# A change to a kernel

A Trainium2 kernel in raw Bass. Each change is traced through the code before it is run; then its result is given, and at the end why.

## The inputs

The reference program's inputs, by name, type and shape:

~~~text
x: float32 [32, 32, 256]
itok_B_1_198: int32 [32]
itok_Bx257_0_4111: int32 [32, 257]
itok_B_37_3939: int32 [32]
L0_cond_weights: float32 [200, 32, 32]
L1_cond_Wq: float32 [256, 256]
L1_cond_Wk: float32 [128, 256]
L1_cond_Wv: float32 [128, 256]
L1_cond_Wo: float32 [256, 256]
L1_cond_q_norm_scale: float32 [32]
L1_cond_k_norm_scale: float32 [32]
L1_cond_k_blocks: float32 [4112, 4, 16, 32]
L1_cond_v_blocks: float32 [4112, 4, 16, 32]
~~~

## The kernel

This version passes the check below. Parts that the changes do not touch are left out, as marked.

~~~python
from contextlib import ExitStack
import numpy as np
import concourse.bass as bass
from concourse import mybir
P = 128
B, C, T = 32, 32, 256
S = 200
H, G, HD = 8, 4, 32
H2 = H // G
BLOCK, WINDOW, NBLK = 16, 128, 257
NPHYS = 16 * NBLK
THETA, EPS = 10000.0, 1e-06
SCALE = 256.0 ** -0.5
QB = P // C
NQ = B // QB
ROWS = B * C
QUAD = 32
MS = WINDOW // BLOCK
EN = 3
NE = EN * B
KEYS = (MS + EN) * BLOCK
TAIL = EN * BLOCK
BH = P // MS
UNITS = B // 2
HALF = 4
KV = 2 * G * HD
BROW = BLOCK * KV
NCH = 4
BIG = 8192.0
MASKED = 1e30
PI = float(np.float32(np.pi))
INV_2PI = float(np.float32(1 / (2 * np.pi)))
MAGIC = 1.5 * 2.0 ** 23
# ... lines 34 to 37 left out
ALU = mybir.AluOpType
ACT = mybir.ActivationFunctionType
X = mybir.AxisListType.X
def two_pi_parts():
    parts, rest = [], 2 * np.pi
    for _ in range(2):
        scale = 2.0 ** (11 - np.floor(np.log2(rest)))
        part = np.floor(rest * scale) / scale
        parts.append(float(part))
        rest -= part
    return parts + [float(np.float32(rest))]
CONST_COLS = {
# ... lines 50 to 70 left out
SPREAD_COLS = 3 * P
FIRST_CONSTS = 9
SECOND_CONSTS = 14
def const_slices():
    out, at = {}, 0
    for name, n in CONST_COLS.items():
        out[name] = slice(at, at + n)
        at += n
    return out, at
# ... lines 80 to 109 left out
def mask_constants():
    return np.zeros((1, 1), np.float32), np.zeros((1, 1), np.float32)
def build(nc, x, cond, kv_len, tables_len, cond_w, w_qkv, w_o, q_scale, k_scale, kv_rows,
# ... lines 113 to 115 left out
    tail_image = nc.dram_tensor("tail_image", (NE, BROW), F32, kind="Internal").ap()
    main_values = nc.dram_tensor("main_values", (B, WINDOW, G * HD), F32, kind="Internal").ap()
    tail_values = nc.dram_tensor("tail_values", (B, TAIL, G * HD), F32, kind="Internal").ap()
    with ExitStack() as ctx:
        def sb(name, shape, dt=F32):
            return ctx.enter_context(nc.sbuf_tensor(name, shape, dt))
        def sem(name):
            return ctx.enter_context(nc.semaphore(name))
        cst = sb("cst", [P, width - SPREAD_COLS])
        at_cst = {name: slice(w.start - SPREAD_COLS, w.stop - SPREAD_COLS) for name, w in where.items()}
        def const(name, rows=slice(0, P)):
            return cst[rows, at_cst[name]]
        ident = const("ident")
# ... lines 129 to 168 left out
        idx_dest = sb("idx_dest", [P, NQ], I32)
        kvu = sb("kvu", [P, UNITS])
        lo = sb("lo", [P, UNITS])
        hi = sb("hi", [P, UNITS])
        first_key = sb("first_key", [P, UNITS])
        middle = sb("middle", [P, UNITS])
        reach = sb("reach", [P, UNITS])
        mask = sb("mask", [P, UNITS, KEYS], BF16)
        away = mask[:, :, :].bitcast(F16)
        posf = sb("posf", [P, NQ])
# ... lines 179 to 181 left out
        w1p = sb("w1p", [P, 2, HD])
        wneg = sb("wneg", [P, 2, HD // 2])
        cosw = sb("cosw", [P, 2, NQ, HD])
        sinw = sb("sinw", [P, 2, NQ, HD])
        x1 = sb("x1", [P, NQ, T])
        x1T = sb("x1T", [P, NQ, 2, P])
        ssk = sb("ssk", [P, NQ, G])
        ssq = sb("ssq", [P, NQ, H])
        rk1 = sb("rk1", [P, HALF, G, HD])
        rk2 = sb("rk2", [P, HALF, G, HD])
        newkv = sb("newkv", [P, NQ, KV])
        q_cos = x_sb
        q_sin = sb("q_sin", [P, NQ, H * HD])
        q_scale_rows = sb("q_scale_rows", [P, UNITS, G])
        V1 = sb("V1", [P, B, G * HD])
        V2 = sb("V2", [P, B, G * HD])
        KT = sb("KT", [P, B, KEYS])
        QT = sb("QT", [P, B, H2, C])
        Sm = sb("Sm", [P, 2, G, KEYS])
        nmax = sb("nmax", [P, UNITS, G])
        esum = sb("esum", [P, UNITS, G])
        rsum = sb("rsum", [P, UNITS, G])
        Pm = sb("Pm", [P, 3, G, KEYS])
        PT2 = sb("PT2", [P, 2, G, P])
        def reused(t, at, shape):
            flat = t.rearrange("p b h t -> p (b h t)") if len(t.shape) == 4 else t
            n = int(np.prod(shape))
            names = "abc"[:len(shape)]
            return flat[:, at:at + n].rearrange(f"p ({' '.join(names)}) -> p {' '.join(names)}",
                                                **dict(zip(names, shape)))
        PT1 = reused(newkv[:, :, :].rearrange("p j n -> p (j n)"), 0, (2, G, P))
        oT = reused(newkv[:, :, :].rearrange("p j n -> p (j n)"), 2 * G * P, (2, H2, P))
        spread_kv = KT[0:B, 6:9, :].rearrange("p b k -> p (b k)")[:, 0:SPREAD_COLS]
        wsel = KT[0:B, 0:6, :].rearrange("p b k -> p (b k)")[:, 0:C * C]
        turned = KT[0:B, 9:15, :].rearrange("p b k -> p (b k)")[:, 0:C * C].rearrange("c (b d) -> c b d", b=B)
        beats, later = (reused(QT[:, :, :, :], k * NQ * NE // 2, (NQ * NE // 2,)).bitcast(F16).rearrange(
            "p (j n) -> p j n", j=NQ) for k in range(2))
        sqk = reused(Sm[:, :, :, :], 0, (NQ, G, HD))
        sqq = reused(Pm[:, :, :, :], 0, (NQ, H, HD))
        bank = [ctx.enter_context(nc.psum_tensor(f"bank{i}", [P, 512], F32)) for i in range(8)]
        def two_tiles(i):
            return bank[i][:, :].rearrange("p (j n) -> p j n", j=2)
# ... lines 224 to 226 left out
        ps_S = bank[0:4]
        ps_PT1, ps_PT2 = bank[4], bank[5]
        ps_oT = bank[6][:, 0:2 * P]
        ps_y = bank[7][:, 0:T]
        l_kvcol, l_spread, l_kvrow, l_condcol, l_cst1, l_cst2, l_cst3, l_wq, l_wkv, l_wo, l_scale = (
# ... lines 232 to 250 left out
        tail_values_here = sem("tail_values_here")
# ... lines 252 to 259 left out
        mask_done = sem("mask_done")
        pad_zero = sem("pad_zero")
        diag_done = sem("diag_done")
        entry_ps = sem("entry_ps")
# ... lines 264 to 279 left out
        q_rms_done = sem("q_rms_done")
        q_read = sem("q_read")
        qrow_done = sem("qrow_done")
        x1_ps = sem("x1_ps")
        x1_done = sem("x1_done")
        qt_ps = sem("qt_ps")
        qt_done = sem("qt_done")
        kt_ps = sem("kt_ps")
        kt_act = sem("kt_act")
        kt_dve = sem("kt_dve")
        s_ps = [sem(f"s_ps{g}") for g in range(G)]
        masked_done = sem("masked_done")
        exp_done = sem("exp_done")
        rsum_done = sem("rsum_done")
        norm_done = sem("norm_done")
        pt1_ps = sem("pt1_ps")
        pt2_ps = sem("pt2_ps")
        pt1_done = sem("pt1_done")
        pt2_done = sem("pt2_done")
        ot_ps = sem("ot_ps")
        ot_done = sem("ot_done")
        y_ps = sem("y_ps")
        y_done = sem("y_done")
        y_stored = sem("y_stored")
        def every_partition(row, n):
            return row.rearrange("(a n) -> a n", a=1).to_broadcast([P, n])
        def half(g):
            return slice(HALF * g, HALF * (g + 1))
        wqkv_rows = w_qkv.rearrange("(k p) n -> p k n", p=P)
        table_cells = tables_len.rearrange("b (n a) -> (b n) a", a=1)
        cache_blocks = kv_rows.rearrange("(n o) f -> n (o f)", o=BLOCK)
        image_rows = tail_image.rearrange("n (o f) -> (n o) f", f=KV)
        KT_ACT = (0, 2, 4, 6)
        def copy_keys(copy, n):
            o = BLOCK // 4 * (n % 4)
            if 4 <= n < 8:
                return copy(KT[:, :, WINDOW:].rearrange("p b (e o) -> p b e o", o=BLOCK)[:, :, :, o:o + 4],
                            bank[min(n, 7)][:, 0:4 * NE].rearrange("p (o b e) -> p b e o", o=4, e=EN))
            batches = slice(BH * (n // 8), BH * (n // 8 + 1))
            return copy(KT[:, batches, 0:WINDOW].rearrange("p b (s o) -> p b s o", o=BLOCK)[:, :, :, o:o + 4],
                        bank[min(n, 7)][:, :].rearrange("p (o b s) -> p b s o", o=4, s=MS))
        block = ctx.enter_context(nc.Block())
        @block.sync
        def _(sp):
            x_rows = x.rearrange("(j p) f -> p j f", p=P)
            sp.dma_start(kv_col[:, :], kv_len.rearrange("(b a) -> b a", a=1)).then_inc(l_kvcol, 16)
            sp.dma_start(spread_kv, consts[0:B, where["spread_kv"]]).then_inc(l_spread, 16)
            for g in range(2):
                sp.dma_start(x_sb[:, half(g), :], x_rows[:, half(g), :]).then_inc(l_x[g], 16)
            sp.dma_start(wqkv_sb[:, :, H * HD:], wqkv_rows[:, :, H * HD:]).then_inc(l_wkv, 16)
            sp.dma_start(wqkv_sb[:, :, 0:H * HD], wqkv_rows[:, :, 0:H * HD]).then_inc(l_wq, 16)
            sp.wait_ge(tails_here, 16)
            sp.dma_start(tail_image, KVt[0:NE, :]).then_inc(tails_stored, 16)
            sp.dma_start(wo_sb[:, :, :], w_o.rearrange("(k p) n -> p k n", p=P)).then_inc(l_wo, 16)
            def store_values(c):
                h, rows = c // 2, slice(64 * (c % 2), 64 * (c % 2 + 1))
                sp.wait_ge(mains_here[h], 16)
                sp.wait_ge(mains_again[h], 16)
                sp.dma_start(main_values[8 * c:8 * (c + 1)].rearrange("b (s o) d -> (b s) o d", o=BLOCK),
                             KVm[rows, h, :].rearrange("p (o f) -> p o f", f=KV)[:, :, G * HD:]
                             ).then_inc(values_stored[c], 16)
            def load_values(c):
                sp.wait_ge(values_stored[c], 16)
                sp.dma_start(V1[:, 8 * c:8 * (c + 1), :], main_values[8 * c:8 * (c + 1)].rearrange("b k d -> k b d")
                             ).then_inc(values_here[c], 16)
            sp.wait_ge(tails_again, 16)
            sp.dma_start(tail_values.rearrange("b (e o) d -> (b e) o d", o=BLOCK),
                         KVt[0:NE, :].rearrange("p (o f) -> p o f", f=KV)[:, :, G * HD:]
                         ).then_inc(tail_values_stored, 16)
            store_values(0)
            sp.wait_ge(tail_values_stored, 16)
            sp.wait_ge(pad_zero, 2)
            sp.dma_start(V2[0:TAIL, :, :], tail_values.rearrange("b k d -> k b d")).then_inc(tail_values_here, 16)
            load_values(0)
            store_values(1)
            store_values(2)
            load_values(1)
            store_values(3)
            load_values(2)
            load_values(3)
            out_rows = out.rearrange("(j p) f -> p j f", p=P)
            for q in range(NQ):
                sp.wait_ge(y_done, q + 1)
                sp.dma_start(out_rows[:, q, :], x1[:, q, :]).then_inc(y_stored, 16)
            sp.wait_ge(y_stored, 16 * NQ)
        @block.gpsimd
        def _(pool):
            def pick(i):
                return bass.IndirectOffsetOnAxis(ap=i, axis=0)
            pool.wait_ge(l_condcol, 16)
            pool.indirect_dma_start(wsel[:, :], None, cond_w, pick(cond_col[:, 0:1]),
                                    bounds_check=S - 1, oob_is_err=False).then_inc(wsel_here, 16)
            pool.wait_ge(idx_table_done, 1)
            pool.indirect_dma_start(blk_i[0:NE, 2:3], None, table_cells, pick(idx_table[0:NE, 2:3]),
                                    bounds_check=B * (NBLK + 1) - 1, oob_is_err=False).then_inc(blk_tail_here, 16)
            for h in range(2):
                pool.indirect_dma_start(blk_i[:, h:h + 1], None, table_cells, pick(idx_table[:, h:h + 1]),
                                        bounds_check=B * (NBLK + 1) - 1, oob_is_err=False).then_inc(blk_main_here, 16)
            pool.wait_ge(blk_tail_here, 16)
            pool.indirect_dma_start(KVt[0:NE, :], None, cache_blocks, pick(blk_i[0:NE, 2:3]),
                                    bounds_check=NPHYS - 1, oob_is_err=False).then_inc(tails_here, 16)
            pool.wait_ge(blk_main_here, 32)
            pool.wait_ge(tails_here, 16)
            for h in range(2):
                pool.indirect_dma_start(KVm[:, h, :], None, cache_blocks, pick(blk_i[:, h:h + 1]),
                                        bounds_check=NPHYS - 1, oob_is_err=False).then_inc(mains_here[h], 16)
            pool.wait_ge(idx_dest_done, 1)
            pool.wait_ge(tails_stored, 16)
            for j in range(NQ):
                if j % HALF == 0:
                    pool.wait_ge(newk_done, j // HALF + 1)
                if j % 2 == 0:
                    pool.wait_ge(newv_done, j // 2 + 1)
                pool.indirect_dma_start(image_rows, pick(idx_dest[:, j:j + 1]), newkv[:, j, :], None,
                                        bounds_check=NE * BLOCK - 1, oob_is_err=False).then_inc(new_stored, 16)
            pool.wait_ge(new_stored, 16 * NQ)
            pool.wait_ge(idx_rep_done, 1)
            pool.indirect_dma_start(KVt[0:NE, :], None, tail_image, pick(idx_rep[0:NE, 2:3]),
                                    bounds_check=NE - 1, oob_is_err=False).then_inc(tails_again, 16)
            pool.wait_ge(mains_here[0], 16)
            pool.indirect_dma_start(KVm[:, 0, :], None, tail_image, pick(idx_rep[:, 0:1]),
                                    bounds_check=NE - 1, oob_is_err=False).then_inc(mains_again[0], 16)
            pool.wait_ge(mains_here[1], 16)
            pool.indirect_dma_start(KVm[:, 1, :], None, tail_image, pick(idx_rep[:, 1:2]),
                                    bounds_check=NE - 1, oob_is_err=False).then_inc(mains_again[1], 16)
            for u in range(UNITS):
                pool.wait_ge(rsum_done, u + 1)
                nc.gpsimd.tensor_tensor(
                    Pm[:, u % 3, :, :], Pm[:, u % 3, :, :],
                    rsum[:, u, :].rearrange("p (g a) -> p g a", a=1).to_broadcast([P, G, KEYS]),
                    ALU.mult).then_inc(norm_done, 1)
        @block.scalar
        def _(act):
            sizes = list(CONST_COLS.values())
            lead, first, second = (sum(sizes[:n]) for n in (1, FIRST_CONSTS, SECOND_CONSTS))
            act.dma_start(cond_col[:, :], cond.rearrange("(b a) -> b a", a=1)).then_inc(l_condcol, 16)
            act.dma_start(cst[:, 0:first - lead], consts[:, lead:first]).then_inc(l_cst1, 16)
            act.dma_start(kv_row[:, :], every_partition(kv_len, B)).then_inc(l_kvrow, 16)
            act.dma_start(cst[:, first - lead:second - lead], consts[:, first:second]).then_inc(l_cst2, 16)
            act.dma_start(cst[:, second - lead:], consts[:, second:]).then_inc(l_cst3, 16)
            act.dma_start(nscale[:, 0, :], every_partition(q_scale, HD)).then_inc(l_scale, 16)
            act.dma_start(nscale[:, 1, :], every_partition(k_scale, HD)).then_inc(l_scale, 16)
            act_steps = [0]
            def act_step(ins):
                act_steps[0] += 1
                ins.then_inc(act_own, 1)
            def act_sync():
                act.wait_ge(act_own, act_steps[0])
            nc.scalar.memzero(PT2[:, :, :, :].rearrange("p s g m -> p (s g m)")).then_inc(pad_zero, 1)
            nc.scalar.memzero(V2[:, :, :].rearrange("p b d -> p (b d)")).then_inc(pad_zero, 1)
            act.wait_ge(l_kvrow, 16)
            act.wait_ge(l_cst1, 16)
            plus, minus = (const("magic")[:, k:k + 1] for k in range(2))
            for c in range(QB):
                rows = slice(QUAD * c, QUAD * (c + 1))
                nc.scalar.activation(posf[rows, :], kv_row[rows, c:B:QB], ACT.Identity,
                                     bias=const("row_t", rows)).then_inc(pos_done, 1)
            act.wait_ge(pos_done, QB)
            for j in range(NQ):
                act_step(nc.scalar.activation(
                    ang[:, :, j, :],
                    const("inv_freq").rearrange("p (k f) -> p k f", k=1).to_broadcast([P, 2, HD // 2]),
                    ACT.Copy, scale=posf[:, j:j + 1]))
            act_sync()
            act_step(nc.scalar.activation(turns[:, 1, :, :], ang[:, 1, :, :], ACT.Identity, scale=INV_2PI,
                                          bias=const("quarter")))
# ... lines 446 to 449 left out
            nc.scalar.activation(turns[:, :, :, :], turns[:, :, :, :], ACT.Identity, bias=minus
                                 ).then_inc(turns_done, 1)
            act.wait_ge(trig_arg, 1)
            nc.scalar.activation(trig[:, :, :, :], ang[:, :, :, :], ACT.Sin).then_inc(trig_done, 1)
            act.wait_ge(x1T_ps, QB)
            for g in range(2):
                for i in range(QB):
                    nc.scalar.copy(x1T[:, half(g), :, QUAD * i:QUAD * (i + 1)].rearrange("p j k d -> p (j k) d"),
                                   bank[i][:, 256 * g:256 * (g + 1)].rearrange("p (n d) -> p n d", d=C)
                                   ).then_inc(x1T_done, 1)
            def split_kv(k):
                act.wait_ge(kv_ps, k + 1)
                nc.scalar.activation(sqk[:, 2 * k:2 * k + 2, :, :],
                                     two_tiles(4 + k)[:, :, 0:G * HD].rearrange("p j (h d) -> p j h d", d=HD),
                                     ACT.Square).then_inc(k_sq_done, 1)
                nc.scalar.copy(newkv[:, 2 * k:2 * k + 2, G * HD:], two_tiles(4 + k)[:, :, G * HD:]
                               ).then_inc(newv_done, 1)
            def root(rms, g, summed, done):
                act.wait_ge(summed, g + 1)
                nc.scalar.activation(rms[:, half(g), :], rms[:, half(g), :], ACT.Sqrt,
                                     bias=const("eps"), scale=1.0 / HD).then_inc(done, 1)
# ... lines 471 to 475 left out
            root(ssk, 1, k_ss_done, k_rms_done)
            act.wait_ge(limits_done, 2)
            act.wait_ge(l_cst3, 16)
            for u in range(UNITS):
                nc.scalar.activation(away[:, u, :], const("keys"), ACT.Abs, bias=middle[:, u:u + 1]
                                     ).then_inc(away_done, 1)
            for k in range(NQ // 2):
                act.wait_ge(qp_ps, k + 1)
                nc.scalar.activation(sqq[:, 2 * k:2 * k + 2, :, :],
                                     two_tiles(k).rearrange("p j (h d) -> p j h d", d=HD),
                                     ACT.Square).then_inc(q_sq_done, 1)
            for k in range(NQ // 2):
                act.wait_ge(x1_ps, k + 1)
                nc.scalar.copy(x1[:, 2 * k:2 * k + 2, :].rearrange("p j f -> p (j f)"), bank[4 + k][:, :]
                               ).then_inc(x1_done, 1)
            for k in range(NQ // 2):
                act.wait_ge(qt_ps, k + 1)
                nc.scalar.copy(QT[:, 8 * k:8 * (k + 1), :, :],
                               bank[4 + k][:, :].rearrange("p (h b t) -> p b h t", h=H2, b=8)).then_inc(qt_done, 1)
            act.wait_ge(q_ss_done, 2)
            for i in range(QB):
                for h in range(H2):
                    src = slice(QUAD * i, QUAD * (i + 1))
                    to = slice(64 * (i % 2) + QUAD * h, 64 * (i % 2) + QUAD * (h + 1))
                    nc.scalar.activation(q_scale_rows[to, i // 2:UNITS:2, :], ssq[src, :, G * h:G * (h + 1)],
                                         ACT.Sqrt, bias=const("eps", src), scale=1.0 / HD).then_inc(q_rms_done, 1)
            def place_keys(n):
                act.wait_ge(kt_ps, n + 1)
                copy_keys(nc.scalar.copy, n).then_inc(kt_act, 1)
            for n in KT_ACT:
                place_keys(n)
            def exps(u):
                for g in range(G):
                    act.wait_ge(masked_done, G * u + g + 1)
                    if u >= 3 and g == 0:
                        act.wait_ge(pt1_ps, u - 2)
                        act.wait_ge(pt2_ps, u - 2)
                    nc.scalar.activation(Pm[:, u % 3, g, :], Sm[:, u % 2, g, :], ACT.Exp, scale=-1.0,
                                         bias=nmax[:, u, g:g + 1], accum_out=esum[:, u, g:g + 1]
                                         ).then_inc(exp_done, 1)
            def copy_pt1(u):
                act.wait_ge(pt1_ps, u + 1)
                if u >= 2:
                    act.wait_ge(ot_ps, u - 1)
                nc.scalar.copy(PT1[:, u % 2, :, :].rearrange("p g m -> p (g m)"), ps_PT1[:, :]).then_inc(pt1_done, 1)
            for n in range(UNITS + 2):
                if n < UNITS:
                    exps(n)
                if n < 4:
                    place_keys(8 + n)
                if n >= 2:
                    copy_pt1(n - 2)
        @block.vector
        def _(dve):
            steps = [0]
            def step(ins):
                steps[0] += 1
                ins.then_inc(dve_own, 1)
            def sync():
                dve.wait_ge(dve_own, steps[0])
            def link(ins):
                step(ins)
                sync()
# ... lines 539 to 548 left out
            link(nc.vector.transpose(turned.rearrange("c b d -> c d b"),
                                     wsel.rearrange("b (c d) -> b d c", c=C)))
            for i in range(QB):
                nc.vector.tensor_tensor(
                    wcd[QUAD * i:QUAD * (i + 1), :, :], turned[:, i:B:QB, :],
# ... lines 554 to 560 left out
            def per_entry(t):
                return t.rearrange("p (b a) -> p b a", a=1).to_broadcast([P, B, EN])
# ... lines 563 to 566 left out
            for par in range(2):
# ... lines 568 to 570 left out
                step(nc.vector.tensor_scalar(first_key[rows, :], kvr_f[rows, 1, par:B:2], -float(BLOCK),
                                             float(WINDOW), ALU.mult, ALU.add))
            dve.wait_ge(pos_done, QB)
            step(nc.vector.tensor_copy(pos_i[:, :], posf[:, :]))
            link(nc.vector.tensor_scalar(kvj_i[:, :], posf[:, :], const("row_t"), None, ALU.subtract))
# ... lines 576 to 590 left out
            def per_tile_entry(t):
                return t.rearrange("p (j a) -> p j a", a=1).to_broadcast([P, NQ, NE])
            def entries(t):
                return t.rearrange("p (a n) -> p a n", a=1).to_broadcast([P, NQ, NE])
# ... lines 595 to 612 left out
            nc.vector.tensor_scalar(entry_diag[:, :], const("ident", slice(0, NE))[:, 0:NE], blk_f[0:NE, 2:3], None,
                                    ALU.mult).then_inc(diag_done, 1)
# ... lines 615 to 656 left out
            def per_tile(w):
                return w.rearrange("p (a f) -> p a f", a=1).to_broadcast([P, NQ, nh])
            def rotation_tables(part):
                for at in (0, nh):
                    step(nc.vector.tensor_tensor(cosw[:, part, :, at:at + nh], trig[:, 1, :, :],
                                                 per_tile(w1p[:, part, at:at + nh]), ALU.mult))
                step(nc.vector.tensor_tensor(sinw[:, part, :, 0:nh], trig[:, 0, :, :],
                                             per_tile(wneg[:, part, :]), ALU.mult))
                link(nc.vector.tensor_tensor(sinw[:, part, :, nh:], trig[:, 0, :, :],
                                             per_tile(w1p[:, part, 0:nh]), ALU.mult))
            def table(t, part, tile, at, n, heads):
                return t[:, part, tile:tile + 2, at:at + n].rearrange("p j (a d) -> p j a d", a=1).to_broadcast(
                    [P, 2, heads, n])
            def rotate_keys(g):
                for k in range(2):
                    dve.wait_ge(newv_done, 2 * g + k + 1)
                    src = two_tiles(4 + 2 * g + k)[:, :, 0:G * HD].rearrange("p j (h d) -> p j h d", d=HD)
                    tile, at = 2 * (2 * g + k), slice(2 * k, 2 * k + 2)
                    step(nc.vector.tensor_tensor(rk1[:, at, :, :], src, table(cosw, 1, tile, 0, HD, G),
                                                 ALU.mult))
                    step(nc.vector.tensor_tensor(rk2[:, at, :, 0:nh], src[:, :, :, nh:],
                                                 table(sinw, 1, tile, 0, nh, G), ALU.mult))
                    step(nc.vector.tensor_tensor(rk2[:, at, :, nh:], src[:, :, :, 0:nh],
                                                 table(sinw, 1, tile, nh, nh, G), ALU.mult))
                sync()
            def scaled(rows, r1, rms, g, heads):
                return nc.vector.tensor_tensor(
                    rows.rearrange("p j (h d) -> p j h d", d=HD), r1[:, :, :, :],
                    rms[:, half(g), :].rearrange("p j (h a) -> p j h a", a=1).to_broadcast([P, HALF, heads, HD]),
                    ALU.mult)
# ... lines 687 to 696 left out
            def heads(t, k):
                return t[:, 2 * k:2 * k + 2, :].rearrange("p j (h d) -> p j h d", d=HD)
# ... lines 699 to 707 left out
            for g in range(2):
                nc.vector.tensor_reduce(ssq[:, half(g), :], sqq[:, half(g), :, :], X, ALU.add).then_inc(q_ss_done, 1)
            for u in range(UNITS):
                dve.wait_ge(away_done, u + 1)
                nc.vector.tensor_scalar(mask[:, u, :], away[:, u, :], reach[:, u:u + 1], MASKED,
                                        ALU.is_gt, ALU.mult).then_inc(mask_done, 1)
            dve.wait_ge(q_rms_done, 2 * QB)
            link(nc.vector.reciprocal(q_scale_rows[:, :, :], q_scale_rows[:, :, :]))
            for n in range(8):
                if n not in KT_ACT:
                    dve.wait_ge(kt_ps, n + 1)
                    copy_keys(nc.vector.tensor_copy, n).then_inc(kt_dve, 1)
            def masked(u):
                if u == 0:
                    dve.wait_ge(mask_done, UNITS)
                if u >= 2:
                    dve.wait_ge(exp_done, G * (u - 1))
                for g in range(G):
                    dve.wait_ge(s_ps[g], u + 1)
                    nc.vector.tensor_tensor_reduce(
                        Sm[:, u % 2, g, :], ps_S[g][:, 0:KEYS], mask[:, u, :], q_scale_rows[:, u, g:g + 1], 3e38,
                        ALU.add, ALU.min,
                        nmax[:, u, g:g + 1]).then_inc(masked_done, 1)
            def invert(u):
                dve.wait_ge(exp_done, G * (u + 1))
                nc.vector.reciprocal(rsum[:, u, :], esum[:, u, :]).then_inc(rsum_done, 1)
            def copy_pt2(u):
                dve.wait_ge(pt2_ps, u + 1)
                if u == 0:
                    dve.wait_ge(pad_zero, 1)
                if u >= 2:
                    dve.wait_ge(ot_ps, u - 1)
                nc.vector.tensor_copy(PT2[0:TAIL, u % 2, :, :].rearrange("p g m -> p (g m)"), ps_PT2[0:TAIL, :]
                                      ).then_inc(pt2_done, 1)
            def copy_ot(q):
                dve.wait_ge(ot_ps, 2 * (q + 1))
                if q >= 2:
                    dve.wait_ge(y_ps, q - 1)
                nc.vector.tensor_copy(oT[:, q % 2, :, :].rearrange("p h (i t) -> p i h t", i=QB),
                                      ps_oT.rearrange("p (i h t) -> p i h t", i=QB, h=H2)).then_inc(ot_done, 1)
            def finish_y(q):
                dve.wait_ge(y_ps, q + 1)
                if q == 0:
                    dve.wait_ge(x1_done, NQ // 2)
                nc.vector.tensor_tensor(x1[:, q, :], ps_y, x1[:, q, :], ALU.add).then_inc(y_done, 1)
            for n in range(UNITS + 4):
                if n < UNITS:
                    masked(n)
                if 1 <= n < UNITS + 1:
                    invert(n - 1)
                if 2 <= n < UNITS + 2:
                    copy_pt2(n - 2)
                if n >= 4 and n % 2 == 0:
                    copy_ot((n - 4) // 2)
                if n >= 5 and n % 2 == 1:
                    finish_y((n - 5) // 2)
        @block.tensor
        def _(pe):
            def x1_columns(j):
                for k in range(2):
                    for i in range(QB):
                        rows = slice(QUAD * i, QUAD * (i + 1))
                        last = nc.tensor.matmul(bank[i][:, C * (2 * j + k):C * (2 * j + k + 1)],
                                                x_sb[rows, j, P * k:P * (k + 1)], wcd[rows, j, :],
                                                start=True, stop=True, skip_group_check=True)
                        if j == NQ - 1 and k == 1:
                            last.then_inc(x1T_ps, 1)
            def project(k, to, columns, done):
                for j in range(2):
                    for f in range(2):
                        last = nc.tensor.matmul(to[:, j, :], x1T[:, 2 * k + j, f, :], wqkv_sb[:, f, columns],
                                                start=(f == 0), stop=(f == 1))
                last.then_inc(done, 1)
            pe.wait_ge(l_spread, 16)
            pe.wait_ge(slots_done, 1)
            for k in range(3):
                last = nc.tensor.matmul(ps_slots[:, k:k + 1], spread_kv[:, P * k:P * (k + 1)], slot_f[:, :],
                                        start=(k == 0), stop=(k == 2), skip_group_check=True)
            last.then_inc(slots_ps, 1)
            for g in range(2):
                pe.wait_ge(l_x[g], 16)
            pe.wait_ge(wcd_done, QB)
            for j in range(NQ):
                x1_columns(j)
            pe.wait_ge(l_cst3, 16)
            pe.wait_ge(diag_done, 1)
            nc.tensor.matmul(ps_entry, const("ones", slice(0, NE)), entry_diag[:, :], start=True, stop=True
                             ).then_inc(entry_ps, 1)
            pe.wait_ge(rows_pick_done, 1)
            nc.tensor.matmul(ps_rows, const("same_i", slice(0, NE)), row_pick[:, :, :].rearrange("p w n -> p (w n)"),
                             start=True, stop=True).then_inc(rows_ps, 1)
            pe.wait_ge(l_wkv, 16)
            for k in range(NQ // 2):
                pe.wait_ge(x1T_done, QB * (k // 2 + 1))
                if k == 2:
                    pe.wait_ge(rows_taken, 1)
# ... lines 804 to 807 left out
            for k in range(NQ // 2):
                pe.wait_ge(newv_done, k + 1)
                pe.wait_ge(newk_done, k // 2 + 1)
                for j in range(2):
                    for f in range(2):
                        last = nc.tensor.transpose(two_tiles(4 + k)[:, j, P * f:P * (f + 1)],
                                                   x1T[:, 2 * k + j, f, :], ident)
                last.then_inc(x1_ps, 1)
            def q_columns(k):
                pe.wait_ge(qrow_done, 3 * (k + 1))
                pe.wait_ge(x1_done, k + 1)
                for h in range(H2):
                    for j in range(2):
                        for part in (q_cos, q_sin):
                            last = nc.tensor.matmul(bank[4 + k][:, 256 * h + P * j:256 * h + P * (j + 1)],
                                                    part[:, 2 * k + j, P * h:P * (h + 1)], ident,
                                                    start=(part is q_cos), stop=(part is q_sin))
                last.then_inc(qt_ps, 1)
            for k in range(NQ // 2):
                q_columns(k)
            def k_columns(n):
                o = 4 * (n % 4)
                for k in range(4):
                    keys = slice((o + k) * KV, (o + k) * KV + G * HD)
                    if 4 <= n < 8:
                        last = nc.tensor.transpose(bank[min(n, 7)][:, NE * k:NE * (k + 1)], KVt[0:NE, keys],
                                                   ident[0:NE, 0:NE])
                    else:
                        last = nc.tensor.transpose(bank[min(n, 7)][:, P * k:P * (k + 1)], KVm[:, n // 8, keys], ident)
                last.then_inc(kt_ps, 1)
            pe.wait_ge(mains_here[0], 16)
            for n in range(8):
# ... lines 840 to 846 left out
            def scores(u):
                if u == 0:
                    pe.wait_ge(kt_act, len(KT_ACT))
                    pe.wait_ge(kt_dve, 8 - len(KT_ACT))
                if u == UNITS // 2:
                    pe.wait_ge(kt_act, len(KT_ACT) + 4)
                for par in range(2):
                    b = 2 * u + par
                    for g in range(G):
                        if u >= 1 and par == 0:
                            pe.wait_ge(masked_done, G * (u - 1) + g + 1)
                        rows = slice(QUAD * g, QUAD * (g + 1))
                        last = nc.tensor.matmul(ps_S[g][64 * par:64 * (par + 1), 0:KEYS],
                                                QT[rows, b, :, :].rearrange("p h t -> p (h t)"), KT[rows, b, :],
                                                start=True, stop=True, skip_group_check=True)
                        if par == 1:
                            last.then_inc(s_ps[g], 1)
            def p_columns(u):
                pe.wait_ge(norm_done, u + 1)
                if u >= 1:
                    pe.wait_ge(pt1_done, u)
                for g in range(G):
                    last = nc.tensor.transpose(ps_PT1[:, P * g:P * (g + 1)], Pm[:, u % 3, g, 0:WINDOW], ident)
                last.then_inc(pt1_ps, 1)
                if u >= 1:
                    pe.wait_ge(pt2_done, u)
                for g in range(G):
                    last = nc.tensor.transpose(ps_PT2[0:TAIL, P * g:P * (g + 1)], Pm[:, u % 3, g, WINDOW:], ident)
                last.then_inc(pt2_ps, 1)
            def values(u):
                if u % 4 == 0:
                    pe.wait_ge(values_here[u // 4], 16)
                if u == 0:
                    pe.wait_ge(tail_values_here, 16)
                if u % 2 == 0 and u >= 2:
                    pe.wait_ge(ot_done, u // 2)
                pe.wait_ge(pt1_done, u + 1)
                pe.wait_ge(pt2_done, u + 1)
                for vals, cols in ((V1, PT1), (V2, PT2)):
                    for par in range(2):
                        for g in range(G):
                            at = P * (u % 2) + 64 * par
                            last = nc.tensor.matmul(
                                ps_oT[QUAD * g:QUAD * (g + 1), at:at + 64], vals[:, 2 * u + par, HD * g:HD * (g + 1)],
                                cols[:, u % 2, g, 64 * par:64 * (par + 1)],
                                start=(vals is V1 and u % 2 == 0 and par == 0), stop=True, skip_group_check=True)
                last.then_inc(ot_ps, 1)
            def output(q):
                if q == 0:
                    pe.wait_ge(l_wo, 16)
                if q == 0:
                    pe.wait_ge(kt_act, len(KT_ACT) + 4)
                else:
                    pe.wait_ge(y_done, q)
                pe.wait_ge(ot_done, q + 1)
                for h in range(H2):
                    last = nc.tensor.matmul(ps_y, oT[:, q % 2, h, :], wo_sb[:, h, :], start=(h == 0), stop=(h == 1))
                last.then_inc(y_ps, 1)
            for n in range(UNITS + 4):
                if n < UNITS:
                    scores(n)
                if n < 4:
                    if n == 0:
                        pe.wait_ge(mains_here[1], 16)
                        pe.wait_ge(mains_again[1], 16)
                    else:
                        pe.wait_ge(kt_act, len(KT_ACT) + n)
                    k_columns(8 + n)
                if 3 <= n < UNITS + 3:
                    values(n - 3)
                if 2 <= n < UNITS + 2:
                    p_columns(n - 2)
                if n >= 5 and n % 2 == 1:
                    output((n - 5) // 2)
def kernel(x, itok_B_1_198, itok_Bx257_0_4111, itok_B_37_3939, L0_cond_weights, L1_cond_Wq, L1_cond_Wk,
           L1_cond_Wv, L1_cond_Wo, L1_cond_q_norm_scale, L1_cond_k_norm_scale, L1_cond_k_blocks,
           L1_cond_v_blocks):
    import concourse.bacc as bacc
    import ml_dtypes
    from concourse.bass_utils import run_bass_kernel_spmd as run
    def q_order(w):
        return np.asarray(w).reshape(G, H2, HD, -1).transpose(1, 0, 2, 3).reshape(H * HD, -1)
    wo_T = np.asarray(L1_cond_Wo).T
    mask_left, mask_band = mask_constants()
    arrays = {
        "x": np.asarray(x).reshape(ROWS, T),
        "cond": np.asarray(itok_B_1_198),
        "kv_len": np.asarray(itok_B_37_3939),
        "tables_len": np.concatenate([np.asarray(itok_Bx257_0_4111), np.asarray(itok_B_37_3939)[:, None]], axis=1),
        "cond_w": np.asarray(L0_cond_weights).reshape(S, C * C),
        "w_qkv": np.concatenate([q_order(L1_cond_Wq).T, np.asarray(L1_cond_Wk).T, np.asarray(L1_cond_Wv).T], axis=1),
        "w_o": q_order(wo_T),
        "q_scale": np.asarray(L1_cond_q_norm_scale),
        "k_scale": np.asarray(L1_cond_k_norm_scale),
        "kv_rows": np.concatenate([np.asarray(a).transpose(0, 2, 1, 3).reshape(NPHYS * BLOCK, G * HD)
                                   for a in (L1_cond_k_blocks, L1_cond_v_blocks)], axis=1),
        "consts": constants(),
        "mask_left": mask_left.astype(ml_dtypes.bfloat16),
        "mask_band": mask_band.astype(ml_dtypes.bfloat16),
    }
    nc = bacc.Bacc("TRN2", target_bir_lowering=False, num_devices=1)
    arrays = {k: np.ascontiguousarray(a) for k, a in arrays.items()}
    aps = [nc.dram_tensor(k, a.shape, mybir.dt.from_np(a.dtype), kind="ExternalInput").ap()
           for k, a in arrays.items()]
    out = nc.dram_tensor("out", (ROWS, T), F32, kind="ExternalOutput").ap()
    new_rows = nc.dram_tensor("new_rows", (ROWS, 2 * G * HD), F32, kind="Internal").ap()
    dyn_mask = nc.dram_tensor("dyn_mask", (B, KEYS), BF16, kind="Internal").ap()
    build(nc, *aps, out, new_rows, dyn_mask)
    r = run(nc, [arrays], core_ids=[0])
    return r.results[0]["out"].reshape(B, C, T)
~~~

## The check

Each version is built for the chip and then run in the instruction-level simulator with its race detector on. The run must end, and the outputs must be finite and agree with the reference within bounds. A version can fail by a data race, a semaphore race, a deadlock, NaN or inf, wrong values, a read of memory that it has not written, or a refusal by the build. The simulator fills memory that was never written with NaN and refuses most reads of bytes that still belong to an earlier tile.

## Change 1, to the kernel above

~~~diff
--- before.py
+++ after.py
@@ -194,7 +194,7 @@
         q_sin = sb("q_sin", [P, NQ, H * HD])
         q_scale_rows = sb("q_scale_rows", [P, UNITS, G])
         V1 = sb("V1", [P, B, G * HD])
-        V2 = sb("V2", [P, B, G * HD])
+        V2 = sb("V2", [P, NQ, 2, G * HD])
         KT = sb("KT", [P, B, KEYS])
         QT = sb("QT", [P, B, H2, C])
         Sm = sb("Sm", [P, 2, G, KEYS])
@@ -202,6 +202,7 @@
         esum = sb("esum", [P, UNITS, G])
         rsum = sb("rsum", [P, UNITS, G])
         Pm = sb("Pm", [P, 3, G, KEYS])
+        Pt = sb("Pt", [P, 2, G, 2, 64])
         PT2 = sb("PT2", [P, 2, G, P])
         def reused(t, at, shape):
             flat = t.rearrange("p b h t -> p (b h t)") if len(t.shape) == 4 else t
@@ -292,11 +293,13 @@
         exp_done = sem("exp_done")
         rsum_done = sem("rsum_done")
         norm_done = sem("norm_done")
+        tail_norm_done = sem("tail_norm_done")
         pt1_ps = sem("pt1_ps")
         pt2_ps = sem("pt2_ps")
         pt1_done = sem("pt1_done")
         pt2_done = sem("pt2_done")
         ot_ps = sem("ot_ps")
+        quad_ps = sem("quad_ps")
         ot_done = sem("ot_done")
         y_ps = sem("y_ps")
         y_done = sem("y_done")
@@ -349,7 +352,11 @@
             store_values(0)
             sp.wait_ge(tail_values_stored, 16)
             sp.wait_ge(pad_zero, 2)
-            sp.dma_start(V2[0:TAIL, :, :], tail_values.rearrange("b k d -> k b d")).then_inc(tail_values_here, 16)
+            for odd in range(2):
+                for par in range(2):
+                    sp.dma_start(V2[64 * odd:64 * odd + TAIL, :, par, :],
+                                 tail_values[2 * odd + par::QB].rearrange("q k d -> k q d")
+                                 ).then_inc(tail_values_here, 16)
             load_values(0)
             store_values(1)
             store_values(2)
@@ -404,10 +411,15 @@
                                     bounds_check=NE - 1, oob_is_err=False).then_inc(mains_again[1], 16)
             for u in range(UNITS):
                 pool.wait_ge(rsum_done, u + 1)
-                nc.gpsimd.tensor_tensor(
-                    Pm[:, u % 3, :, :], Pm[:, u % 3, :, :],
-                    rsum[:, u, :].rearrange("p (g a) -> p g a", a=1).to_broadcast([P, G, KEYS]),
-                    ALU.mult).then_inc(norm_done, 1)
+                inverse = rsum[:, u, :].rearrange("p (g a) -> p g a", a=1)
+                nc.gpsimd.tensor_tensor(Pm[:, u % 3, :, 0:WINDOW], Pm[:, u % 3, :, 0:WINDOW],
+                                        inverse.to_broadcast([P, G, WINDOW]), ALU.mult).then_inc(norm_done, 1)
+                if u == 0:
+                    pool.wait_ge(pad_zero, 2)
+                if u >= 4 and u % 2 == 0:
+                    pool.wait_ge(pt2_ps, u // 2 - 1)
+                nc.gpsimd.tensor_tensor(Pt[:, u // 2 % 2, :, u % 2, 0:TAIL], Pm[:, u % 3, :, WINDOW:],
+                                        inverse.to_broadcast([P, G, TAIL]), ALU.mult).then_inc(tail_norm_done, 1)
         @block.scalar
         def _(act):
             sizes = list(CONST_COLS.values())
@@ -425,8 +437,8 @@
                 ins.then_inc(act_own, 1)
             def act_sync():
                 act.wait_ge(act_own, act_steps[0])
-            nc.scalar.memzero(PT2[:, :, :, :].rearrange("p s g m -> p (s g m)")).then_inc(pad_zero, 1)
-            nc.scalar.memzero(V2[:, :, :].rearrange("p b d -> p (b d)")).then_inc(pad_zero, 1)
+            nc.scalar.memzero(V2[:, :, :, :].rearrange("p q r d -> p (q r d)")).then_inc(pad_zero, 1)
+            nc.scalar.memzero(Pt[:, :, :, :, :].rearrange("p s g u k -> p (s g u k)")).then_inc(pad_zero, 1)
             act.wait_ge(l_kvrow, 16)
             act.wait_ge(l_cst1, 16)
             plus, minus = (const("magic")[:, k:k + 1] for k in range(2))
@@ -509,7 +521,7 @@
                     act.wait_ge(masked_done, G * u + g + 1)
                     if u >= 3 and g == 0:
                         act.wait_ge(pt1_ps, u - 2)
-                        act.wait_ge(pt2_ps, u - 2)
+                        act.wait_ge(tail_norm_done, u - 2)
                     nc.scalar.activation(Pm[:, u % 3, g, :], Sm[:, u % 2, g, :], ACT.Exp, scale=-1.0,
                                          bias=nmax[:, u, g:g + 1], accum_out=esum[:, u, g:g + 1]
                                          ).then_inc(exp_done, 1)
@@ -731,16 +743,14 @@
             def invert(u):
                 dve.wait_ge(exp_done, G * (u + 1))
                 nc.vector.reciprocal(rsum[:, u, :], esum[:, u, :]).then_inc(rsum_done, 1)
-            def copy_pt2(u):
-                dve.wait_ge(pt2_ps, u + 1)
-                if u == 0:
-                    dve.wait_ge(pad_zero, 1)
-                if u >= 2:
-                    dve.wait_ge(ot_ps, u - 1)
-                nc.vector.tensor_copy(PT2[0:TAIL, u % 2, :, :].rearrange("p g m -> p (g m)"), ps_PT2[0:TAIL, :]
+            def copy_pt2(q):
+                dve.wait_ge(pt2_ps, q + 1)
+                if q >= 2:
+                    dve.wait_ge(quad_ps, q - 1)
+                nc.vector.tensor_copy(PT2[:, q % 2, :, :].rearrange("p g m -> p (g m)"), ps_PT2[:, :]
                                       ).then_inc(pt2_done, 1)
             def copy_ot(q):
-                dve.wait_ge(ot_ps, 2 * (q + 1))
+                dve.wait_ge(quad_ps, q + 1)
                 if q >= 2:
                     dve.wait_ge(y_ps, q - 1)
                 nc.vector.tensor_copy(oT[:, q % 2, :, :].rearrange("p h (i t) -> p i h t", i=QB),
@@ -755,8 +765,8 @@
                     masked(n)
                 if 1 <= n < UNITS + 1:
                     invert(n - 1)
-                if 2 <= n < UNITS + 2:
-                    copy_pt2(n - 2)
+                if n >= 3 and n % 2 == 1 and n < UNITS + 3:
+                    copy_pt2((n - 3) // 2)
                 if n >= 4 and n % 2 == 0:
                     copy_ot((n - 4) // 2)
                 if n >= 5 and n % 2 == 1:
@@ -868,29 +878,40 @@
                 for g in range(G):
                     last = nc.tensor.transpose(ps_PT1[:, P * g:P * (g + 1)], Pm[:, u % 3, g, 0:WINDOW], ident)
                 last.then_inc(pt1_ps, 1)
-                if u >= 1:
-                    pe.wait_ge(pt2_done, u)
+            def p_tail_columns(q):
+                pe.wait_ge(tail_norm_done, 2 * (q + 1))
+                if q >= 1:
+                    pe.wait_ge(pt2_done, q)
                 for g in range(G):
-                    last = nc.tensor.transpose(ps_PT2[0:TAIL, P * g:P * (g + 1)], Pm[:, u % 3, g, WINDOW:], ident)
+                    last = nc.tensor.transpose(ps_PT2[:, P * g:P * (g + 1)], Pt[:, q % 2, g, :, :].rearrange("p u k -> p (u k)"), ident)
                 last.then_inc(pt2_ps, 1)
             def values(u):
                 if u % 4 == 0:
                     pe.wait_ge(values_here[u // 4], 16)
                 if u == 0:
-                    pe.wait_ge(tail_values_here, 16)
+                    pe.wait_ge(tail_values_here, 64)
                 if u % 2 == 0 and u >= 2:
                     pe.wait_ge(ot_done, u // 2)
                 pe.wait_ge(pt1_done, u + 1)
-                pe.wait_ge(pt2_done, u + 1)
-                for vals, cols in ((V1, PT1), (V2, PT2)):
-                    for par in range(2):
-                        for g in range(G):
-                            at = P * (u % 2) + 64 * par
+                for par in range(2):
+                    for g in range(G):
+                        at = P * (u % 2) + 64 * par
+                        last = nc.tensor.matmul(
+                            ps_oT[QUAD * g:QUAD * (g + 1), at:at + 64], V1[:, 2 * u + par, HD * g:HD * (g + 1)],
+                            PT1[:, u % 2, g, 64 * par:64 * (par + 1)],
+                            start=(u % 2 == 0 and par == 0), stop=True, skip_group_check=True)
+                last.then_inc(ot_ps, 1)
+            def tail_part(q):
+                pe.wait_ge(pt2_done, q + 1)
+                for par in range(2):
+                    for g in range(G):
+                        for odd in range(2):
+                            rows, at = slice(64 * odd, 64 * (odd + 1)), P * odd + 64 * par
                             last = nc.tensor.matmul(
-                                ps_oT[QUAD * g:QUAD * (g + 1), at:at + 64], vals[:, 2 * u + par, HD * g:HD * (g + 1)],
-                                cols[:, u % 2, g, 64 * par:64 * (par + 1)],
-                                start=(vals is V1 and u % 2 == 0 and par == 0), stop=True, skip_group_check=True)
-                last.then_inc(ot_ps, 1)
+                                ps_oT[QUAD * g:QUAD * (g + 1), at:at + 64], V2[rows, q, par, HD * g:HD * (g + 1)],
+                                PT2[rows, q % 2, g, 64 * par:64 * (par + 1)],
+                                start=False, stop=True, skip_group_check=True)
+                last.then_inc(quad_ps, 1)
             def output(q):
                 if q == 0:
                     pe.wait_ge(l_wo, 16)
@@ -914,8 +935,12 @@
                     k_columns(8 + n)
                 if 3 <= n < UNITS + 3:
                     values(n - 3)
+                    if n % 2 == 0:
+                        tail_part((n - 4) // 2)
                 if 2 <= n < UNITS + 2:
                     p_columns(n - 2)
+                    if n % 2 == 1:
+                        p_tail_columns((n - 3) // 2)
                 if n >= 5 and n % 2 == 1:
                     output((n - 5) // 2)
 def kernel(x, itok_B_1_198, itok_Bx257_0_4111, itok_B_37_3939, L0_cond_weights, L1_cond_Wq, L1_cond_Wk,
~~~

### Trace

1. The diff, hunk by hunk.
 - V2 becomes [P, NQ, 2, G*HD]; a new Pt is [P, 2, G, 2, 64].
 - New semaphores are tail_norm_done and quad_ps.
 - SP fills V2 with four DMAs on tail_values_here, two per partition half.
 - Pool splits the normalisation: the main part stays in Pm (norm_done), the tail goes to Pt (tail_norm_done).
 - ACT memzeros V2 and Pt instead of PT2 and V2 (pad_zero).
 - exps waits tail_norm_done in place of pt2_ps.
 - copy_pt2 goes per pair q and copies 128 rows; copy_ot waits quad_ps.
 - PE gains p_tail_columns (bank 5) and tail_part (bank 6); values keeps V1 only.
 - The PE and DVE outer loops get new call points.

2. Space. QB = 4, NQ = 8, UNITS = 16. V2 falls from 32·128·4 = 16384 to 8·2·128·4 = 8192 bytes per partition. Pt adds 2·4·2·64·4 = 4096. The total shrinks.

3. Does V2 hold the right batch? `tail_values[2 * odd + par::QB]` gives b = 4q + 2·odd + par in 8 rows, laid at `V2[64 * odd:64 * odd + TAIL, :, par, :]`, shape [48, 8, 128] on both sides. The pair q holds u = 2q + odd and b = 2u + par = 4q + 2·odd + par, so it matches. Rows 48–63 and 112–127 come from the memzero; `sp.wait_ge(pad_zero, 2)` needs both memzeros, and the PE waits for 64, which is all four DMAs.

4. Is Pt fully written before a read? Columns 48–63 come from the memzero. Pool waits pad_zero 2 at u = 0, then writes `Pt[:, u // 2 % 2, :, u % 2, 0:TAIL]`. For q = 0, u = 0 and 1 fill both halves of slot 0; `tail_norm_done >= 2` orders the transpose. At u = 4, slot 0 is reused after `pt2_ps >= 1`, which is p_tail_columns(0). At u = 14, slot 1 waits pt2_ps 6, which is q = 5, its previous user. An odd u follows the even one on Pool. Operands are all in SBUF, legal for GpSimd.

5. Pm reuse. exps(3) overwrites slot 0 after pt1_ps 1 and tail_norm_done 1. The readers of u = 0 are the PE transpose (pt1_ps) and the Pool tail product (tail_norm_done); the in-place product precedes the transpose through norm_done. Closed by these two waits.

6. PT2 lost its memzero. Its copy now writes all 128 partitions of `PT2[:, q % 2, :, :]` from a bank that four 128×128 transposes fill, 512 fp32 columns. No stale row remains. Slot reuse: q = 2 waits quad_ps 1, tail_part(0). Bank 5 is rewritten only after pt2_done q. Earlier users of bank 5 (key copies) close at scores(0) through kt_act and kt_dve.

7. Can the loops deadlock? PE n = 3: scores(3), values(0), p_columns(1), p_tail_columns(0), which needs tail_norm_done 2, from invert(1) on DVE at n = 2. DVE n = 3: copy_pt2(0). PE n = 4: values(1), then tail_part(0), with pt2_done 1 coming from DVE n = 3, whose own needs are scores(3), exps(2) and p_tail_columns(0). DVE n = 4: copy_ot(0) after quad_ps 1. PE n = 5: values(2) waits ot_done 1, p_tail_columns(1) needs tail_norm_done 4, from invert(3) at DVE n = 4 before copy_ot(0). A middle trip, n = 10: tail_part(3) needs copy_pt2(3), DVE n = 9. Last: p_tail_columns(7) at n = 17, copy_pt2(7) at n = 17, tail_part(7) and copy_ot(7) at n = 18, output(7) at n = 19. No cycle appears, and counts reach 8 for pt2_ps, pt2_done and quad_ps.

8. Are the accumulation bits right? V1 matmuls use start at u even, par 0, once per quadrant g; that clears bank 6 for that quadrant. par 1 and odd u overwrite clear bits. tail_part comes after both units with start=False and adds to columns P·odd + 64·par, all already written. The flags and sums agree with the old arithmetic. PT1 slots are still released by ot_ps, after the V1 matmuls.

9. Do the tail matmuls conflict with each other? The inner loop is `for odd in range(2)` with `rows, at = slice(64 * odd, 64 * (odd + 1)), P * odd + 64 * par`. For par = 0, g = 0: first V2 and PT2 rows 0–63 into ps_oT[0:32, 0:64], then rows 64–127 into ps_oT[0:32, 128:192]. Row tiles are 0–63 and 64–127; the column tile is the same 32 partitions; both outputs lie in bank 6, quadrant 0. The two use disjoint array rows, so they can run together. The Trainium skill (PSUM) states that different row tiles cannot access one bank at the same time, that the hardware does not arbitrate, and that two such TensorE writes to one bank × quadrant raise PSUM_COLLISION at four or more columns; each has 64 columns here.

10. Does anything order the pair? Between the two there is no wait; only the last matmul carries an increment, quad_ps. The Trainium skill (TensorE) gives in-order start and end for matmuls, but with row-tiled ones overlapping a few nanoseconds apart, so queue order does not separate their writes. Disjoint columns do not help, since the collision goes by bank and quadrant. The next pair, g = 1, again alternates 0–63 and 64–127 in bank 6, in another quadrant.

11. How do the other row-tiled matmuls behave? x1_columns sends row tile i to `bank[i]`; scores sends row tile g to `ps_S[g]`, one bank each. The old V2 matmuls contracted all 128 rows, so there was no second row tile there. Sharing one bank among row tiles is new in tail_part.

12. Weighing. Addressing, padding, slots, counts, flags and progress hold. The one fault found is two row tiles writing bank 6 with nothing between them, met first in tail_part(0) and repeated in every pair. The forecast is a PSUM bank conflict. The doubt is whether the race detector looks at row tiles of one engine; if it does not, the values are right.

Verdict before the run: it fails with a data race (chance of passing: 34 in 100).

### Result

The version failed with a data race.

~~~text
PsumBankConflict: PSUM bank conflict (core 0): PE WRITE(bank6) and the earlier PE WRITE(bank6) both use PSUM bank 6, partitions 0-31, and nothing orders them: the earlier instruction is PE instruction #266 and engine PE is only synchronized with PE instructions through #249. PSUM collision: two Tensor Engine matmuls from different row tiles (stationary operands at SBUF partitions 0 and 64, tiling mode 64x32) write the same PSUM bank quadrant (partitions 0-31 and 0-31) without ordering. The PE array runs different row tiles of one tiling mode concurrently; on trn2 this is NRT error 1004 (PSUM_COLLISION) at 4 or more fp32 columns per matmul and silently wrong sums at 1-2 columns.
Prior Instruction I-1354 :  PE Matmult wait:S[pt2_done]>=1 out=[dt.float32@bank6_set:[[512, 32], [1, 64]]] in=[dt.float32@PT2_set:[[1024, 64], [1, 64]], dt.float32@V2_set:[[2048, 64], [1, 32]]] start_tensor_calc=False stop_tensor_calc=True tile_size=(64, 32) tile_position=(0, 0) 
Current Instruction I-1355 :  PE Matmult out=[dt.float32@bank6_set+128:[[512, 32], [1, 64]]] in=[dt.float32@PT2_set+65536:[[1024, 64], [1, 64]], dt.float32@V2_set+131072:[[2048, 64], [1, 32]]] start_tensor_calc=False stop_tensor_calc=True tile_size=(64, 32) tile_position=(64, 0) 
~~~

## Trying a fix

Steps 9 and 10 found it: PE #266 (`tile_position=(0, 0)`) and I-1355 (`(64, 0)`) both write bank 6, partitions 0-31, with PE synchronized only through #249. Every bank is taken, so a repair must put a completed wait between the row tiles; grouping them by `odd` needs one per pair.

~~~diff
--- before.py
+++ after.py
@@ -301,4 +301,5 @@
         ot_ps = sem("ot_ps")
         quad_ps = sem("quad_ps")
+        low_tail_ps = sem("low_tail_ps")
         ot_done = sem("ot_done")
         y_ps = sem("y_ps")
@@ -904,7 +905,10 @@
             def tail_part(q):
                 pe.wait_ge(pt2_done, q + 1)
-                for par in range(2):
-                    for g in range(G):
-                        for odd in range(2):
+                for odd in range(2):
+                    if odd == 1:
+                        last.then_inc(low_tail_ps, 1)
+                        pe.wait_ge(low_tail_ps, q + 1)
+                    for par in range(2):
+                        for g in range(G):
                             rows, at = slice(64 * odd, 64 * (odd + 1)), P * odd + 64 * par
                             last = nc.tensor.matmul(
~~~

All eight matmuls of rows 0-63 now finish before any of rows 64-127 starts. The next low group is already held behind `quad_ps`, `copy_ot` and `ot_done`. PE waits only on its own earlier matmul, so no cycle arises, and the count is one per pair. Each output keeps its columns and accumulation flag. The cost is one more semaphore. The remaining risk is a fault that the first conflict hid in the later pairs or in the numbers. Chance of passing: 90 in 100.

The patched version passed the check.

The pass confirms in the simulator that the added wait orders the row tiles; the patched version was not run on a chip. The patch cures the fault and keeps the tail pairing, giving up overlap between the `odd` groups. "so a repair must put a completed wait between the row tiles" is too strong: contracting all 128 rows, with the other unit's V2 rows zero, would need none.

## Why change 1 failed

The deciding rule is stated by the message and by the Trainium skill's PSUM page: different row tiles may not write one bank quadrant at the same time. Disjoint columns do not help: the two outputs in the message, at `bank6_set` and `bank6_set+128`, have disjoint columns and still conflict. Before the change the V2 matmuls contracted all 128 rows, so no second row tile existed there. The page's chip measurement gives error 1004 at 4 or more fp32 columns; each matmul here has 64, so by that measurement a run on a chip would be expected to end with that error. This kernel on a chip: not run.

The trace in hindsight. The forecast was right. Steps 9 and 10 decided it, and step 11 rightly found what protected the passing kernel. The open doubt in step 12, whether the detector looks at row tiles of one engine, is settled: it does. The pass of the patched version fits steps 3 to 8, whose lines it keeps apart from the order of the tail matmuls, in the simulator.

To carry over. When a change splits a matmul's contraction into partition halves, check that matmuls from different row tiles of one tiling mode do not write the same PSUM bank quadrant without a wait or an explicit drain between them, since neither disjoint columns nor queue order keeps them apart.
